# A change to a kernel

A Trainium2 kernel in raw Bass. Each change is traced through the code before it is run; then its result is given, and at the end why.

## The inputs

From the reference program:

~~~python
kernel_name = 'mk_adaln_d2_jaxref_r8_7abfa1'
~~~

The reference program's inputs, by name, type and shape:

~~~text
L0_attn_x: float32 [1, 1024, 256]
L0_attn_Wq: float32 [256, 256]
L0_attn_bq: float32 [256]
L0_attn_Wk: float32 [256, 256]
L0_attn_bk: float32 [256]
L0_attn_Wv: float32 [256, 256]
L0_attn_bv: float32 [256]
L0_attn_Wg: float32 [256, 256]
L0_attn_bg: float32 [256]
L0_attn_Wo: float32 [256, 256]
L0_attn_bo: float32 [256]
L0_ffn_gate_W_packed: int32 [2048, 128]
L0_ffn_gate_scales: float32 [2048, 8]
L0_ffn_up_W_packed: int32 [2048, 128]
L0_ffn_up_scales: float32 [2048, 8]
L0_ffn_down_W_packed: int32 [256, 1024]
L0_ffn_down_scales: float32 [256, 64]
L0_c: float32 [1, 256]
L0_wmod: float32 [256, 1536]
L1_attn_Wq: float32 [256, 256]
L1_attn_bq: float32 [256]
L1_attn_Wk: float32 [256, 256]
L1_attn_bk: float32 [256]
L1_attn_Wv: float32 [256, 256]
L1_attn_bv: float32 [256]
L1_attn_Wo: float32 [256, 256]
L1_attn_bo: float32 [256]
L1_ffn_ln1_w: float32 [256]
L1_ffn_ln2_w: float32 [256]
L1_ffn_Wq: float32 [256, 256]
L1_ffn_Wk: float32 [256, 256]
L1_ffn_Wv: float32 [256, 256]
L1_ffn_Wo: float32 [256, 256]
L1_ffn_A: float32 [256, 16]
L1_ffn_B: float32 [16, 1024]
L1_ffn_W_in_base: float32 [1024, 256]
L1_ffn_W_up_base: float32 [1024, 256]
L1_ffn_W_down: float32 [256, 1024]
L1_c: float32 [1, 256]
L1_wmod: float32 [256, 1536]
~~~

## The kernel

This version passes the check below. Parts that the changes do not touch are left out, as marked.

~~~python
from contextlib import ExitStack
import numpy as np
import concourse.bass as bass
from concourse import mybir
ALU = mybir.AluOpType
ACT = mybir.ActivationFunctionType
AX = mybir.AxisListType.X
F32 = mybir.dt.float32
F32R = mybir.dt.float32r
BF16 = mybir.dt.bfloat16
I32 = mybir.dt.int32
U16 = mybir.dt.uint16
P = 128
T = 1024
D = 256
H = 16
DH = D // H
NT = T // P
KC = D // P
HALF = 512
NH = T // HALF
CHUNK = 64
F0, F1 = 2048, 1024
FC = (F0 // P, F1 // P)
FC_BASE = (0, F0 // P)
R = 16
VW = P + 8
# ... lines 28 to 43 left out
STEPS = [(blk, g, c, kt) for blk, (g, c) in enumerate(BLOCKS) for kt in range(4 * c + 4)]
# ... lines 45 to 47 left out
def p2_cols(c, kt):
    q0 = max(kt * P, c * HALF)
# ... lines 50 to 56 stand in the diff
def attention_order():
    hop = 200.0
# ... lines 59 to 79 left out
        i, half = divmod(scores, 2)
# ... lines 81 to 92 left out
        blk, _, c, kt = STEPS[values]
# ... lines 94 to 110 left out
        t, _, what = min(now, key=lambda x: x[1]) if now else min(choice)
# ... lines 112 to 157 left out
def build(nc, a, out):
    ctx = ExitStack()
    with ctx:
        def sb(name, shape, dt=F32):
            return ctx.enter_context(nc.sbuf_tensor(name, shape, dt))
        def sem(name):
            return ctx.enter_context(nc.semaphore(name))
        def overlay(*groups):
            made, most, size = [], 0, {F32: 4, F32R: 4, I32: 4, BF16: 2, U16: 2}
            for group in groups:
                with ExitStack() as e:
                    made.append([e.enter_context(nc.sbuf_tensor(*x)) for x in group])
                most = max(most, sum(int(np.prod(x[1][1:])) * size[x[2]] for x in group))
            sb("hold_" + groups[0][0][0], [P, most // 4], F32)
            return made
# ... lines 173 to 177 left out
        hT = sb("hT", [P, KC, T])
        h_hi = sb("h_hi", [P, KC, T], F32R)
        h_lo = sb("h_lo", [P, KC, T], F32R)
        (w_hi, w_lo), (attT2,), (parts2,) = overlay(
            [("w_hi", [P, KC, 1024], F32R), ("w_lo", [P, KC, 1024], F32R)],
            [("attT", [P, KC, T], F32)],
# ... lines 184 to 199 stand in the diff
            [("packed_", [P, 3 * F0], I32), ("v1", [P, NT, 2, VW], F32), ("g", [P, NT, D], F32),
             ("qT", [P, KC, T], F32), ("cum", [P, 2, 2, 2, VW], F32), ("km", [P, 2, 2, VW], F32), ("b0", [P, 4 * D], F32R)],
# ... lines 202 to 216 stand in the diff
        vec = sb("vec", [P, 7, KC])
        vrow = sb("vrow", [7 * KC, P])
# ... lines 219 to 221 left out
        gate = sb("gate", [P, 2, 12])
        gtmp = sb("gtmp", [P, 3, 2, 12])
        gbo = sb("gbo", [P, 2, KC])
        gate16 = sb("gate16", [P, KC])
# ... lines 226 to 231 left out
        ident = sb("ident", [P, P])
        identb = sb("identb", [P, P], BF16)
        ones = sb("ones", [P, P])
        bd = sb("bd", [P, VW])
# ... lines 236 to 248 left out
        woa = sb("woa", [P, KC, 96])
        b_raw = sb("b_raw", [P, F1])
# ... lines 251 to 257 stand in the diff
            wt_hi wt_lo
            ln_stats ln_mv ln_ve ln_sd ln_rs ln_xn ln_t ln_f ln_hi ln_hl
            pj vj qk_b v_b g_b rp_t1 rp_t2 rp_add el_ex el_f sg
            q_t q_e kv kmd cu oc cd cr ca att_w
            att_t at_e wo_m ysem bt x_upd
# ... lines 263 to 268 left out
        S = {n: sem(n) for n in names}
        block = ctx.enter_context(nc.Block())
        @block.sync
        def _(sp):
            def load(dst, src, s):
                sp.dma_start(dst, src).then_inc(S[s], 16)
            xin = a["L0_attn_x"].rearrange("o (t p) d -> p (o t) d", p=P)
            load(x[:, 0:4, :], xin[:, 0:4, :], "ld_x0")
# ... lines 277 to 290 stand in the diff
            load(rope_s[:, :, :, :], a["rope_sin"].rearrange("p (l t d) -> p l t d", l=2, t=NT), "ld_rope")
            load(wmod0[:, :, 512:1536], wm0[:, :, 512:1536], "ld_wmod0b")
# ... lines 293 to 296 left out
            for i, n in enumerate("qkvo"):
                load(raw[:, i], a[f"L1_attn_W{n}"].rearrange("(o p) k -> p o k", p=P), "ld_raw1")
            load(a_nat[:, :, :], a["L1_ffn_A"].rearrange("(o p) r -> p o r", p=P), "ld_a")
# ... lines 300 to 316 stand in the diff
                load(raw[:, i], a[f"L1_ffn_W{n}"].rearrange("(o p) k -> p o k", p=P), "ld_raw2")
            def parts_out(l, half, dt):
                for is_k in range(2):
                    w2 = 2 * dt + is_k
                    tok = slice(half * HALF, (half + 1) * HALF)
                    sp.wait_ge(S["sp_l"], 8 * l + 4 * half + w2 + 1)
                    sp.dma_start(scr[w2, :, :, tok], part_sets[l][w2][:, :, tok]).then_inc(S[f"pw{dt}"], 16)
            def spread(l, half, dt):
                tok = slice(half * HALF, (half + 1) * HALF)
# ... lines 326 to 363 left out
        def _(pe):
            def mm3(dst, st_hi, st_lo, mv_hi, mv_lo, first, last):
                pe.matmul(dst, st_hi, mv_hi, start=first, stop=False)
                pe.matmul(dst, st_hi, mv_lo, start=False, stop=False)
                return pe.matmul(dst, st_lo, mv_hi, start=False, stop=last)
            def layer_norm(n, half):
                pe.wait_ge(S["ln_xn"], 8 * n + 4 * half + 4)
                for dt in range(KC):
                    u = 2 * half + dt
                    for j in range(4):
                        m = pe.transpose(bank[u][:, j * P:(j + 1) * P],
                                         xn[:, 4 * half + j, dt * P:(dt + 1) * P], ident[:, :])
                    m.then_inc(S["ln_t"], 1)
            def token_major(t, dst, c0, c1, bias=None):
                for kc in range(KC):
# ... lines 379 to 385 stand in the diff
                for dt in range(KC):
                    if k == 0 and half == 1:
                        pe.wait_ge(S["at_e"], dt + 1)
# ... lines 389 to 399 left out
            def update(r, half):
                pe.wait_ge(S["ysem"], 4 * r + 2 * half + 2)
                for v in range(2 * half, 2 * half + 2):
                    if v >= 2:
                        pe.wait_ge(S["x_upd"], 4 * r + v - 1)
                    for j in range(2 * v, 2 * v + 2):
                        for dt in range(KC):
                            m = pe.transpose(bank[6 + v % 2][:, j % 2 * D + dt * P:j % 2 * D + (dt + 1) * P],
# ... lines 408 to 419 stand in the diff
                if N:
                    pe.wait_ge(S["gl_s"], N)
# ... lines 422 to 428 stand in the diff
                        pe.wait_ge(S["mm_ok"], half + 1)
                    m = pe.matmul(bank[4][:, :], b_hi[0:96, i * P:(i + 1) * P], m_hi[0:96, tok],
                                  start=False, stop=True)
# ... lines 432 to 459 stand in the diff
            pe.wait_ge(S["ld_vec"], 16 * 7)
            pe.transpose(bank[4][:, 0:7 * KC], vrow[:, :], ident[0:7 * KC, 0:7 * KC]).then_inc(S["vec_t"], 1)
            def modulation(wmod, l, b, to, j):
                for kc in range(KC):
# ... lines 464 to 475 stand in the diff
                if t:
                    pe.wait_ge(S["q_e"], t)
                for dt in range(KC):
# ... lines 479 to 495 stand in the diff
                for f in range(2):
                    for r in range(2):
                        c = 2 * t + r
                        rows = slice(CHUNK * r, CHUNK * (r + 1))
                        m = pe.matmul(bank[1][rows, f * VW:(f + 1) * VW],
# ... lines 501 to 507 stand in the diff
                t = s - 2
                if s < NT:
                    pe.wait_ge(S["ln_hl"], 2 * (s // 4) + 2)
                    if s >= 2:
                        pe.wait_ge(S["qk_b"], s - 1)
# ... lines 513 to 529 stand in the diff
                    token_major(s, bank[5 + 2 * (s % 2)][:, :], 512, 1024, b0).then_inc(S["vj"], 1)
# ... lines 531 to 534 left out
                if 3 <= s < 6:
# ... lines 536 to 540 left out
                    if s == 5:
                        m.then_inc(S["mod_mm"], 1)
                if s == 7:
                    pe.wait_ge(S["mod_cp"], 2)
                if t >= 0:
                    out_pair(t)
# ... lines 547 to 564 stand in the diff
            pe.wait_ge(S["wt_lo"], 7)
            pe.wait_ge(S["wt_hi"], 9)
# ... lines 567 to 574 left out
            for w in range(8):
# ... lines 576 to 579 left out
                for j in range(4):
                    c0 = is_k * D + dt * P
# ... lines 582 to 711 left out
            for half in range(2):
                pe.wait_ge(S["h_ok"], 2 * half + 2)
                tok = slice(half * HALF, (half + 1) * HALF)
# ... lines 715 to 718 left out
            for half in range(2):
                pe.wait_ge(S["at_e"], 8 + 2 * half + 2)
                for kc in range(KC):
                    m = pe.matmul(bank[2 + half][0:96, :], woa[:, kc, :],
                                  attT[2][:, kc, half * HALF:(half + 1) * HALF], start=kc == 0, stop=kc == KC - 1)
# ... lines 724 to 736 stand in the diff
                elif i == 9:
                    act.wait_ge(S["ld_raw2"], 64)
                    act.wait_ge(S["pw1"], 16 * 4)
                src = raw0[:, i] if i < 5 else raw[:, (i - 5) % 4]
                act.copy(dst[:, :, off:off + D], src).then_inc(S["wt_hi"], 1)
            def layer_norm_std(n, half):
                act.wait_ge(S["ln_ve"], 2 * n + half + 1)
                act.activation(sd[:, 4 * half:4 * half + 4], ve[:, 4 * half:4 * half + 4], ACT.Sqrt
                               ).then_inc(S["ln_sd"], 1)
            def layer_norm_mod(n, half):
                l, second = divmod(n, 2)
                act.wait_ge(S["mod_ok"], (1, 2, 3, 3)[n])
                for dt in range(KC):
                    u = 2 * half + dt
                    act.wait_ge(S["ln_t"], 4 * n + u + 1)
                    act.activation(hT[:, dt, half * HALF:(half + 1) * HALF], bank[u][:, :], ACT.Identity,
                                   scale=onep[:, l, 6 * second + 2 + dt:6 * second + 3 + dt],
                                   bias=mod[:, l, 6 * second + dt:6 * second + dt + 1]).then_inc(S["ln_f"], 1)
# ... lines 755 to 770 left out
                                   scale=gate[:, k, 4 + dt:5 + dt], bias=gbo[:, k, dt:dt + 1]).then_inc(S["ysem"], 1)
# ... lines 772 to 799 left out
            def attention(l):
                act.activation(sd[:, 0:1], minus1[:, :], ACT.Exp)
                for what, i, *at in ORDER:
# ... lines 803 to 826 left out
                    elif what == "copy":
# ... lines 828 to 830 left out
                            act.wait_ge(S["ot"], n - 1)
# ... lines 832 to 872 stand in the diff
            for s in range(NT + 2):
                t = s - 2
                if s < NT:
                    act.wait_ge(S["pj"], s + 1)
                    act.copy(qk[:, s, :], bank[4 + 2 * (s % 2)][:, :]).then_inc(S["qk_b"], 1)
# ... lines 878 to 889 left out
                if s < NT:
                    act.wait_ge(S["vj"], s + 1)
                    vg = bank[5 + 2 * (s % 2)]
                    act.copy(v1[:, s, :, 0:P], vg[:, 0:D].rearrange("p (f k) -> p f k", f=2)).then_inc(S["v_b"], 1)
                    act.copy(g[:, s, :], vg[:, D:2 * D]).then_inc(S["g_b"], 1)
                if s == 4:
                    act.wait_ge(S["g_b"], 5)
# ... lines 897 to 913 stand in the diff
            v_copy(0)
# ... lines 915 to 936 left out
            for u in range(4):
                half, dt = divmod(u, 2)
                act.wait_ge(S["a_f"], u + 1)
                act.copy(h_hi[:, dt, half * HALF:(half + 1) * HALF], t2[:, u % 2, :]).then_inc(S["a_hi_s"], 1)
            split(1)
            v_copy(1)
            attention(1)
# ... lines 944 to 958 stand in the diff
            def weight_lo(i, off):
                dve.wait_ge(S["wt_hi"], i + 1)
                src = raw0[:, i] if i < 5 else raw[:, (i - 5) % 4]
                dve.tensor_tensor(w_lo[:, :, off:off + D], src, w_hi[:, :, off:off + D].bitcast(F32),
                                  ALU.subtract).then_inc(S["wt_lo"], 1)
# ... lines 964 to 977 left out
            def layer_norm(n, half):
                tiles = slice(4 * half, 4 * half + 4)
                dve.wait_ge(S["ln_sd"], 2 * n + half + 1)
                dve.reciprocal(rs[:, tiles], sd[:, tiles]).then_inc(S["ln_rs"], 1)
                dve.wait_ge(S["ln_rs"], 2 * n + half + 1)
                for t in range(4 * half, 4 * half + 4):
                    dst, src = xn[:, t, :], x[:, t, :]
                    if n == 1:
                        dst, src = dst.rearrange("p (c j) -> p j c", c=KC), src.rearrange("p (j c) -> p j c", c=KC)
                    dve.tensor_scalar(dst, src, mv[:, t, 0:1], rs[:, t:t + 1],
                                      ALU.subtract, ALU.mult).then_inc(S["ln_xn"], 1)
            def high_low(n, half):
                tok = slice(half * HALF, (half + 1) * HALF)
                for dt in range(KC):
                    dve.wait_ge(S["ln_f"], 4 * n + 2 * half + dt + 1)
                    dve.tensor_copy(h_hi[:, dt, tok], hT[:, dt, tok]).then_inc(S["ln_hi"], 1)
                for dt in range(KC):
                    dve.wait_ge(S["ln_hi"], 4 * n + 2 * half + dt + 1)
                    dve.tensor_tensor(h_lo[:, dt, tok], hT[:, dt, tok], h_hi[:, dt, tok].bitcast(F32),
                                      ALU.subtract).then_inc(S["ln_hl"], 1)
            def modulation_copy(i, l, b, at, c0, c1):
                dve.wait_ge(S["mod_mm"], i + 1)
                dve.tensor_copy(mod[:, l, c0:c1], bank[b][:, at:at + c1 - c0]).then_inc(S["mod_cp"], 1)
            def modulation_first():
                modulation_copy(0, 0, 5, 0, 0, 4)
# ... lines 1003 to 1009 stand in the diff
                dve.tensor_scalar(gtmp[:, 1, l, :], mod[:, l, :], -1.0, None, ALU.mult).then_inc(S["mod_1"], 1)
# ... lines 1011 to 1040 left out
            def update(r, half):
                dve.wait_ge(S["ln_xn"], 8 * (r + 1))
                for v in range(2 * half, 2 * half + 2):
                    dve.wait_ge(S["bt"], 4 * r + v + 1)
                    dve.tensor_tensor(x[:, 2 * v:2 * v + 2, :], bank[6 + v % 2][:, :].rearrange("p (t d) -> p t d", t=2),
                                      x[:, 2 * v:2 * v + 2, :], ALU.add).then_inc(S["x_upd"], 1)
# ... lines 1047 to 1147 left out
            def dequantise_value(i):
# ... lines 1149 to 1156 left out
                dve.wait_ge(S["dq"], 5 * i + 5)
                dve.tensor_tensor(nib[:, :], dbl[:, :].bitcast(U16), sgn[:, :], ALU.bitwise_or
# ... lines 1159 to 1170 stand in the diff
                for n in range(units):
                    N = 2 * FC_BASE[f] + n
                    dve.wait_ge(S["gl_s"], N + 1)
                    dve.wait_ge(S["u_m"], N + 1)
# ... lines 1175 to 1198 stand in the diff
            dve.memset(v1[:, :, :, P:VW], 1.0)
            def elu_add(t):
                dve.wait_ge(S["el_ex"], t + 1)
                dve.scalar_tensor_tensor(qk[:, t, :], t1[:, t % 2, :], 1.0, qk[:, t, :], ALU.min, ALU.max
# ... lines 1203 to 1222 stand in the diff
                    dve.wait_ge(S["cr"], t)
                b = bank[1][:, 0:2 * VW].rearrange("p (f e) -> p f e", f=2)
                dve.tensor_scalar(rc[:, 0, :, :], b[:, :, P:VW], 1e-6, None, ALU.add).then_inc(S["cd"], 1)
            def reciprocals(t):
                dve.wait_ge(S["cd"], t + 1)
                if t:
                    dve.wait_ge(S["ca"], t)
# ... lines 1230 to 1240 left out
            for s in range(NT + 2):
# ... lines 1242 to 1253 left out
                    normalise(t)
                if s == 6:
# ... lines 1256 to 1262 stand in the diff
            layer_norm_var(1, 0)
# ... lines 1264 to 1282 stand in the diff
                update(1, half)
# ... lines 1284 to 1321 left out
                    scaled_low(u - 1, "a_hi_s", "ln_hl")
# ... lines 1323 to 1328 stand in the diff
                dve.scalar_tensor_tensor(t2[0:96, half, :], t1[0:96, half, :], 0.1, bank[half][0:96, :],
                                         ALU.mult, ALU.mult).then_inc(S["mm_f"], 1)
                dve.wait_ge(S["mm_f"], half + 1)
                tok = slice(half * HALF, (half + 1) * HALF)
                dve.tensor_copy(m_hi[0:96, tok], t2[0:96, half, :]).then_inc(S["mm_h"], 1)
                dve.wait_ge(S["mm_h"], half + 1)
# ... lines 1335 to 1349 stand in the diff
            pool.memset(tri[:, :], 0.0).then_inc(S["idz"], 1)
            pool.wait_ge(S["idz"], 3)
            pool.affine_select(out=ident[:, :], in_=ident[:, :], compare_op=ALU.not_equal, fill=1.0, base=0,
# ... lines 1353 to 1360 stand in the diff
            pool.affine_select(out=bd[:, P:VW], in_=bd[:, P:VW], compare_op=ALU.is_ge, fill=0.0, base=0,
                               pattern=[[-DH, 8]], channel_multiplier=1).then_inc(S["idz"], 1)
# ... lines 1363 to 1371 left out
            def rope_sin(l, t):
# ... lines 1373 to 1375 left out
                for i in range(2):
# ... lines 1377 to 1379 left out
                    else:
                        v = [z.rearrange("p (h two j) -> p h two j", h=2 * H, two=2) for z in (t2[:, t % 2, :], qk[:, t, :])]
                        s = rope_s[:, l, t, :].rearrange("p (two j) -> p two j", two=2)[:, i, :]
# ... lines 1383 to 1393 stand in the diff
                pool.wait_ge(S["ca"], t + 1)
                pool.tensor_tensor(att[:, t, :], att[:, t, :], g[:, t, :], ALU.mult).then_inc(S["att_w"], 1)
# ... lines 1396 to 1407 left out
            def mlp(f):
                def scaled(i):
# ... lines 1410 to 1414 left out
                    pool.tensor_tensor(
# ... lines 1416 to 1418 left out
                        ALU.mult)
# ... lines 1420 to 1431 stand in the diff
                    if N >= 2:
# ... lines 1433 to 1440 stand in the diff
            pool.wait_ge(S["rp_t2"], 16)
            pool.memset(kr[PARTS_ROWS:PARTS_ROWS + 3, :, :, :].bitcast(F32),
# ... lines 1443 to 1513 left out
~~~

## The check

Each version is built for the chip and then run in the instruction-level simulator with its race detector on. The run must end, and the outputs must be finite and agree with the reference within bounds. A version can fail by a data race, a semaphore race, a deadlock, NaN or inf, wrong values, a read of memory that it has not written, or a refusal by the build. The simulator fills memory that was never written with NaN and refuses most reads of bytes that still belong to an earlier tile.

## Change 1, to the kernel above

~~~diff
--- before.py
+++ after.py
@@ -50,7 +50,10 @@
     return q0, (c + 1) * HALF - q0
 def is_diag(c, kt):
     return kt // 4 == c
-MOD0, MOD1 = 400, 420
+MOD0 = 400
+UNITS = [[(0, 0)] + [x for i in range(1, n) for x in ((i, 0), (i - 1, 1))] + [(n - 1, 1)] for n in FC]
+FREE = [[u.index((i, 1)) + 1 for i in range(n)] for u, n in zip(UNITS, FC)]
+RING_W = 3
 AT_BANK = ((4, 5, 4, 5), (6, 7, 0, 1), (6, 7, 0, 1))
 WO_BANK = ((6, 7, 2, 3), (2, 3, 4, 5))
 RING = 3
@@ -184,16 +187,16 @@
             [("parts2", [P, 2, 3, T], BF16)])
         attT = (hT, hT, attT2)
         woT = [sb(f"woT{i}", [P, KC, D]) for i in range(2)]
-        (wmod0, raw0), (wmod1,), (scale,), (parts, vp), (b_hi, m_hi) = overlay(
+        (wmod0, raw0), (wmod1,), (_, scale), (parts, vp), (b_hi, m_hi) = overlay(
             [("wmod0", [P, KC, 1536], F32), ("raw0", [P, 5, KC, D], F32)],
             [("wmod1", [P, KC, 1536], F32)],
-            [("scale", [P, 4, 6 * P], F32)],
+            [("wmod1_", [P, KC, 1536], F32), ("scale", [P, 4, 6 * P], F32)],
             [("parts", [P, 2, 3, T], BF16), ("vp", [P, NT, H, 32], F32)],
             [("b_hi", [P, F1], F32R), ("m_hi", [P, T], F32R)])
         raw = sb("raw", [P, 4, KC, D])
-        ((packed, wf_hi, wf_lo, wd, nib, sgn, dbl, r16, gl, it, it_hi, it_lo), (_, v1, g, qT, cum, km, b0), (nat,),
+        ((packed, wf_hi2, wf_lo2, wd, nib, sgn, dbl, r16, gl, it, it_hi, it_lo), (_, v1, g, qT, cum, km, b0), (nat,),
          (qr, kr)) = overlay(
-            [("packed", [P, 3 * F0], I32), ("wf_hi", [P, 2, 6 * P], F32R), ("wf_lo", [P, 2, 6 * P], F32R),
+            [("packed", [P, 3 * F0], I32), ("wf_hi2", [P, 2, 6 * P], F32R), ("wf_lo2", [P, 2, 6 * P], F32R),
              ("wd", [P, 2, 6 * P], F32), ("nib", [P, 6 * P], U16), ("sgn", [P, 6 * P], U16),
              ("dbl", [P, 6 * P], BF16), ("r16", [P, 4 * P], U16), ("gl", [P, 2, HALF], F32),
              ("it", [P, 2, HALF], F32), ("it_hi", [P, 2, HALF], F32R), ("it_lo", [P, 2, HALF], F32R)],
@@ -202,15 +205,18 @@
             [("nat", [P, 3 * F0], F32)],
             [("qr", [P, NH, H, HALF], BF16), ("kr", [P, NH, H, HALF], BF16)])
         nat3 = nat[:, :].rearrange("p (m x) -> p m x", m=3)
-        (qk,), (pt,), (parts3,) = overlay([("qk", [P, NT, 2 * D], F32)], [("pt", [P, 4, 2, HALF], F32)],
-                                          [("parts3", [P, 2, 3, T], BF16)])
+        (qk,), (pt,), (parts3,), (wf_hi1, wf_lo1) = overlay(
+            [("qk", [P, NT, 2 * D], F32)], [("pt", [P, 4, 2, HALF], F32)], [("parts3", [P, 2, 3, T], BF16)],
+            [("wf_hi1", [P, 6 * P], F32R), ("wf_lo1", [P, 6 * P], F32R)])
+        wf_hi = [wf_hi2[:, 0, :], wf_hi2[:, 1, :], wf_hi1[:, :]]
+        wf_lo = [wf_lo2[:, 0, :], wf_lo2[:, 1, :], wf_lo1[:, :]]
         part_sets = [[parts[:, 0], parts[:, 1], other[:, 0], other[:, 1]] for other in (parts2, parts3)]
         t1 = sb("t1", [P, 2, HALF])
         t2 = sb("t2", [P, 2, HALF])
         osb = t1
         (b0_raw,), (rb,) = overlay(
             [("b0_raw", [P, 4 * D], F32)], [("rb", [P, T], F32)])
-        ones_r = sb("ones_r", [64, P], F32R)
+        ones_r = sb("ones_r", [P, P], F32R)
         bqk1 = sb("bqk1", [P, 2 * D])
         rope_c = sb("rope_c", [P, 2, NT, DH])
         rope_s = sb("rope_s", [P, 2, NT, DH])
@@ -251,7 +257,7 @@
         psum = ctx.enter_context(nc.psum_tensor("psum", [P, 8, HALF], F32))
         bank = [psum[:, i, :] for i in range(8)]
         scr = nc.dram_tensor("parts_scratch", [4, P, 3, T], BF16, kind="Internal").ap()
-        names = """ld_x0 ld_x1 ld_vec ld_wmod0 ld_wmod0b ld_raw0 ld_b0 b0_zero b0_ok ld_bias ld_rope ld_packed ld_wmod1
+        names = """ld_x0 ld_x1 ld_vec ld_wmod0 ld_wmod0b ld_raw0q ld_raw0k ld_raw0v ld_raw0g ld_raw0o ld_b0 b0_zero b0_ok ld_bias ld_rope ld_packed ld_wmod1
             ld_raw1 ld_raw2 ld_a ld_b
             idz ident_ok const_ok vp_ones kr_ones a_rep_ok b_zero
             silu_c mod_mm mod_cp mod_1 mod_2 mod_ok vec_t vec_ok nib_ok
@@ -277,14 +283,14 @@
             load(x[:, 4:8, :], xin[:, 4:8, :], "ld_x1")
             for i, n in enumerate(["L0_c", "L1_c"]):
                 load(vrow[2 * i:2 * i + 2, :], a[n].rearrange("o (c p) -> (o c) p", p=P), "ld_vec")
+            sp.wait_ge(S["b0_zero"], 1)
+            load(b0_raw[0:64:32, :], a["L0_attn_bias"].partition_broadcast(2), "ld_b0")
             for i, n in enumerate(["L0_attn_bo", "L1_attn_bv", "L1_attn_bo", "L1_ffn_ln1_w", "L1_ffn_ln2_w"]):
                 load(vrow[4 + 2 * i:6 + 2 * i, :], a[n].rearrange("(c p) -> c p", p=P), "ld_vec")
             wm0 = a["L0_wmod"].rearrange("(c p) n -> p c n", p=P)
             load(wmod0[:, :, 0:512], wm0[:, :, 0:512], "ld_wmod0")
-            sp.wait_ge(S["b0_zero"], 1)
-            load(b0_raw[0:64:32, :], a["L0_attn_bias"].partition_broadcast(2), "ld_b0")
             for i, n in enumerate("qkvgo"):
-                load(raw0[:, i], a[f"L0_attn_W{n}"].rearrange("(o p) k -> p o k", p=P), "ld_raw0")
+                load(raw0[:, i], a[f"L0_attn_W{n}"].rearrange("(o p) k -> p o k", p=P), f"ld_raw0{n}")
             load(bqk1[:, 0:D], a["L1_attn_bq"].partition_broadcast(P), "ld_bias")
             load(bqk1[:, D:2 * D], a["L1_attn_bk"].partition_broadcast(P), "ld_bias")
             load(rope_c[:, :, :, :], a["rope_cos"].rearrange("p (l t d) -> p l t d", l=2, t=NT), "ld_rope")
@@ -300,17 +306,23 @@
             sp.wait_ge(S["b_zero"], 1)
             for i in range(3):
                 load(b_raw[32 * i:32 * i + R, :], a["L1_ffn_B"], "ld_b")
-            sp.wait_ge(S["mod_mm"], 2)
-            load(wmod1[:, :, :], a["L1_wmod"].rearrange("(c p) n -> p c n", p=P), "ld_wmod1")
-            sp.wait_ge(S["mod_mm"], 4)
-            for j in range(FC[0] // 2):
+            def scales(j):
                 if j >= 4:
                     sp.wait_ge(S["w_sc"], 2 * (j - 4) + 2)
                 for m, n in enumerate(["gate", "up"]):
                     load(scale[:, j % 4, m * D:(m + 1) * D],
-                         a[f"L0_ffn_{n}_scales"][:, j * D:(j + 1) * D].unsqueeze(1).to_broadcast([8, 16, D]), f"ld_scale{j % 4}")
+                         a[f"L0_ffn_{n}_scales"][:, j * D:(j + 1) * D].unsqueeze(1).to_broadcast([8, 16, D]),
+                         f"ld_scale{j % 4}")
                 load(scale[:, j % 4, 2 * D:3 * D],
                      a["L0_ffn_down_scales"][8 * j:8 * j + 8, :].unsqueeze(1).to_broadcast([8, 16, D]), f"ld_scale{j % 4}")
+            sp.wait_ge(S["wt_hi"], 5)
+            sp.wait_ge(S["wt_lo"], 4)
+            for j in range(4):
+                scales(j)
+            sp.wait_ge(S["mod_mm"], 2)
+            load(wmod1[:, :, :], a["L1_wmod"].rearrange("(c p) n -> p c n", p=P), "ld_wmod1")
+            for j in range(4, FC[0] // 2):
+                scales(j)
             sp.wait_ge(S["wt_hi"], 9)
             sp.wait_ge(S["wt_lo"], 7)
             for i, n in enumerate("qkvo"):
@@ -379,7 +391,7 @@
                     m = mm3(dst, h_hi[:, kc, t * P:(t + 1) * P], h_lo[:, kc, t * P:(t + 1) * P],
                             w_hi[:, kc, c0:c1], w_lo[:, kc, c0:c1], kc == 0, kc == KC - 1 and bias is None)
                 if bias is not None:
-                    m = pe.matmul(dst, ones_r[0:33, :], bias[0:33, c0:c1], start=False, stop=True)
+                    m = pe.matmul(dst, ones_r[:, :], bias[:, c0:c1], start=False, stop=True)
                 return m
             def attention_transposes(k, half):
                 pe.wait_ge(S["att_w"], 8 * k + (4 * half + 4 if k == 0 else 8))
@@ -408,12 +420,10 @@
                                              y[:, half, dt, j % 4 * P:(j % 4 + 1) * P], ident[:, :])
                     m.then_inc(S["bt"], 1)
             def mlp_in(f, n):
-                i, half = divmod(n, 2)
+                i, half = UNITS[f][n]
                 N = 2 * FC_BASE[f] + n
-                b = i % 2
+                w_hi_, w_lo_ = wf_hi[(FC_BASE[f] + i) % RING_W], wf_lo[(FC_BASE[f] + i) % RING_W]
                 if f == 0 and i == 0:
-                    if half == 1:
-                        layer_norm(1, 1)
                     pe.wait_ge(S["ln_hl"], 4 + 2 * half + 2)
                 if half == 0:
                     pe.wait_ge(S["wf_l"], 2 * (FC_BASE[f] + i + 1))
@@ -422,7 +432,7 @@
                 tok = slice(half * HALF, (half + 1) * HALF)
                 for kc in range(KC):
                     w = slice(kc * P, (kc + 1) * P)
-                    m = mm3(bank[4][:, :], wf_hi[:, b, w], wf_lo[:, b, w], h_hi[:, kc, tok], h_lo[:, kc, tok],
+                    m = mm3(bank[4][:, :], w_hi_[:, w], w_lo_[:, w], h_hi[:, kc, tok], h_lo[:, kc, tok],
                             kc == 0, kc == KC - 1 and f == 0)
                 if f == 1:
                     if i == 0:
@@ -432,28 +442,32 @@
                 m.then_inc(S["g_m"], 1)
                 if N:
                     pe.wait_ge(S["it_s"], N)
-                if f == 0 and n == 0:
-                    pe.wait_ge(S["mod_cp"], 4)
+                else:
+                    pe.wait_ge(S["mod_cp"], 3)
                 for kc in range(KC):
                     w = slice(2 * P + kc * P, 2 * P + (kc + 1) * P)
-                    m = mm3(bank[5][:, :], wf_hi[:, b, w], wf_lo[:, b, w], h_hi[:, kc, tok], h_lo[:, kc, tok],
+                    m = mm3(bank[5][:, :], w_hi_[:, w], w_lo_[:, w], h_hi[:, kc, tok], h_lo[:, kc, tok],
                             kc == 0, kc == KC - 1)
                 m.then_inc(S["u_m"], 1)
             def mlp_down(f, n):
-                i, half = divmod(n, 2)
+                i, half = UNITS[f][n]
                 N = 2 * FC_BASE[f] + n
-                b = i % 2
+                w_hi_, w_lo_ = wf_hi[(FC_BASE[f] + i) % RING_W], wf_lo[(FC_BASE[f] + i) % RING_W]
                 pe.wait_ge(S["it_l"], N + 1)
                 for dt in range(KC):
                     w = slice(4 * P + dt * P, 4 * P + (dt + 1) * P)
-                    m = mm3(bank[2 * half + dt][:, :], wf_hi[:, b, w], wf_lo[:, b, w],
+                    m = mm3(bank[2 * half + dt][:, :], w_hi_[:, w], w_lo_[:, w],
                             it_hi[:, N % 2, :], it_lo[:, N % 2, :], i == 0, i == FC[f] - 1)
                 m.then_inc(S["fdn"], 1)
             def mlp(f):
                 units = 2 * FC[f]
                 for n in range(units + 1):
+                    if f == 0 and n == 2:
+                        layer_norm(1, 1)
                     if n < units:
                         mlp_in(f, n)
+                    else:
+                        update(2 * f + 1, 0)
                     if n >= 1:
                         mlp_down(f, n - 1)
             pe.wait_ge(S["ident_ok"], 2)
@@ -464,12 +478,12 @@
                     m = pe.matmul(bank[b][:, to:to + 1], wmod[:, kc, j * P:(j + 1) * P], silc[:, l, kc:kc + 1],
                                   start=kc == 0, stop=kc == KC - 1)
                 return m
+            layer_norm(0, 0)
             pe.wait_ge(S["silu_c"], 1)
             pe.wait_ge(S["ld_wmod0"], 16)
             for j in range(4):
                 m = modulation(wmod0, 0, 5, j, j)
             m.then_inc(S["mod_mm"], 1)
-            layer_norm(0, 0)
             layer_norm(0, 1)
             def q_transpose(t):
                 pe.wait_ge(S["el_f"], t + 1)
@@ -479,17 +493,16 @@
                     m = pe.transpose(bank[0][:, dt * P:(dt + 1) * P], qk[:, t, dt * P:(dt + 1) * P], ident[:, :])
                 m.then_inc(S["q_t"], 1)
             def kv_sums(t):
-                if t == 1:
-                    pe.wait_ge(S["cu"], 1)
-                elif t > 1:
-                    pe.wait_ge(S["kmd"], t - 1)
+                if t:
+                    pe.wait_ge(S["kmd"], t)
                 for f in range(2):
-                    cols, keys = slice(f * VW, (f + 1) * VW), slice(D + f * P, D + (f + 1) * P)
-                    pe.matmul(bank[2][:, cols], qk[0:CHUNK, t, keys], v1[0:CHUNK, t, f, :], start=True, stop=True)
-                    m = pe.matmul(bank[3][:, cols], qk[:, t, keys], v1[:, t, f, :], start=True, stop=True)
+                    for r in range(2):
+                        rows = slice(CHUNK * r, CHUNK * (r + 1))
+                        m = pe.matmul(bank[2 + r][:, f * VW:(f + 1) * VW],
+                                      qk[rows, t, D + f * P:D + (f + 1) * P], v1[rows, t, f, :], start=True, stop=True)
                 m.then_inc(S["kv"], 1)
             def out_pair(t):
-                pe.wait_ge(S["cu"], t + 1)
+                pe.wait_ge(S["cu"], 2 * t + 2)
                 pe.wait_ge(S["q_e"], t + 1)
                 if t:
                     pe.wait_ge(S["ca"], t)
@@ -501,7 +514,7 @@
                                       qT[:, f, c * CHUNK:(c + 1) * CHUNK], cum[:, t % 2, r, f, :], start=True, stop=True)
                 m.then_inc(S["oc"], 1)
             pe.wait_ge(S["mod_cp"], 1)
-            pe.wait_ge(S["wt_lo"], 4)
+            pe.wait_ge(S["wt_lo"], 2)
             pe.wait_ge(S["b0_ok"], 3)
             pe.wait_ge(S["const_ok"], 1)
             for s in range(NT + 2):
@@ -513,17 +526,14 @@
                     token_major(s, bank[4 + 2 * (s % 2)][:, :], 0, 512, b0).then_inc(S["pj"], 1)
                 if s == NT:
                     attention_transposes(0, 0)
-                    pe.wait_ge(S["ld_wmod1"], 16)
-                    pe.wait_ge(S["ca"], t)
-                    for j in range(6):
-                        m = modulation(wmod1, 1, 1, MOD1 + j, j)
-                    m.then_inc(S["mod_mm"], 1)
                 if t >= 0:
                     if t == 0:
                         pe.wait_ge(S["ln_f"], 4)
                     q_transpose(t)
                     kv_sums(t)
                 if s < NT:
+                    if s == 0:
+                        pe.wait_ge(S["wt_lo"], 4)
                     if s >= 2:
                         pe.wait_ge(S["v_b"], s - 1)
                         pe.wait_ge(S["g_b"], s - 1)
@@ -547,18 +557,18 @@
             update(0, 0)
             attention_transposes(0, 1)
             for dt in range(KC):
-                pe.wait_ge(S["cu"], 8)
+                pe.wait_ge(S["kmd"], 8)
                 out_projection(0, 1, dt)
-            for j in range(6, 12):
+            pe.wait_ge(S["q_e"], 8)
+            pe.wait_ge(S["ca"], 8)
+            layer_norm(1, 0)
+            update(0, 1)
+            pe.wait_ge(S["at_e"], 4)
+            pe.wait_ge(S["ld_wmod1"], 16)
+            for j in range(12):
                 m = modulation(wmod1, 1, 5, j, j)
             m.then_inc(S["mod_mm"], 1)
-            update(0, 1)
-            pe.wait_ge(S["q_e"], 8)
-            pe.wait_ge(S["ca"], 8)
-            pe.wait_ge(S["mod_cp"], 3)
-            layer_norm(1, 0)
             mlp(0)
-            update(1, 0)
             update(1, 1)
             layer_norm(2, 0)
             layer_norm(2, 1)
@@ -724,13 +734,12 @@
                 m.then_inc(S["z_m"], 1)
             pe.wait_ge(S["bst"], 2)
             mlp(1)
-            for half in range(2):
-                update(3, half)
+            update(3, 1)
         @block.scalar
         def _(act):
             def weight_hi(i, dst, off):
-                if i == 0:
-                    act.wait_ge(S["ld_raw0"], 80)
+                if i < 5:
+                    act.wait_ge(S[f"ld_raw0{'qkvgo'[i]}"], 16)
                 elif i == 5:
                     act.wait_ge(S["ld_raw1"], 64)
                     act.wait_ge(S["vj"], 8)
@@ -832,41 +841,58 @@
                         act.copy(osb[:, n % 2, :], bank[3][:, :]).then_inc(S["ob"], 1)
             def mlp_weights_hi(f, i):
                 n = FC_BASE[f] + i
-                if n >= 2:
-                    act.wait_ge(S["fdn"], 2 * (n - 1))
+                if i >= RING_W:
+                    act.wait_ge(S["fdn"], 2 * FC_BASE[f] + FREE[f][i - RING_W])
+                elif f:
+                    act.wait_ge(S["fdn"], 2 * FC[0])
                 if f == 0:
                     act.wait_ge(S["w_sc"], i + 1)
                     src = wd[:, i % 2, :].rearrange("p (m k) -> p m k", k=D)
                 else:
                     act.wait_ge(S[f"nat{i}"], 48)
                     src = nat3[:, :, i * D:(i + 1) * D]
-                act.copy(wf_hi[:, i % 2, :].rearrange("p (m k) -> p m k", k=D), src).then_inc(S["wf_h"], 2)
+                act.copy(wf_hi[n % RING_W].rearrange("p (m k) -> p m k", k=D), src).then_inc(S["wf_h"], 2)
             def mlp(f, func):
                 units = 2 * FC[f]
-                for n in range(units + 1):
+                for n in range(units):
                     N = 2 * FC_BASE[f] + n
-                    if n < units:
-                        act.wait_ge(S["g_m"], N + 1)
-                        if N >= 2:
-                            act.wait_ge(S["it_s"], N - 1)
-                        act.activation(gl[:, N % 2, :], bank[4][:, :], func, scale=(4.0, 1.0)[f]).then_inc(S["gl_s"], 1)
-                        act.wait_ge(S["it_s"], N + 1)
-                        if N >= 2:
-                            act.wait_ge(S["fdn"], N - 1)
-                        act.copy(it_hi[:, N % 2, :], it[:, N % 2, :]).then_inc(S["it_h"], 1)
-                    if n % 2 == 0 and n // 2 + 1 < FC[f]:
-                        mlp_weights_hi(f, n // 2 + 1)
+                    act.wait_ge(S["g_m"], N + 1)
+                    if N >= 2:
+                        act.wait_ge(S["it_s"], N - 1)
+                    act.activation(gl[:, N % 2, :], bank[4][:, :], func, scale=(4.0, 1.0)[f]).then_inc(S["gl_s"], 1)
+                    if n == units - 1:
+                        mlp_out(f, 0)
+                    act.wait_ge(S["it_s"], N + 1)
+                    if N >= 2:
+                        act.wait_ge(S["fdn"], N - 1)
+                    act.copy(it_hi[:, N % 2, :], it[:, N % 2, :]).then_inc(S["it_h"], 1)
+                    if n % 2 == 0 and n // 2 + 2 < FC[f]:
+                        mlp_weights_hi(f, n // 2 + 2)
                     if f == 0 and n in (3, 5, 7, 9):
                         i = 5 + (n - 3) // 2
                         weight_hi(i, woT[1] if i == 8 else w_hi, (i - 5) % 3 * D)
+                mlp_out(f, 1)
+            def mlp_out(f, half):
+                for dt in range(KC):
+                    u = 2 * half + dt
+                    if f == 0:
+                        act.wait_ge(S["fdn"], 2 * FC[0] - 2 * (1 - half))
+                        act.activation(y[:, half, dt, :], bank[u][:, :], ACT.Identity, scale=gate16[:, dt:dt + 1]
+                                       ).then_inc(S["ysem"], 1)
+                    else:
+                        act.wait_ge(S["fs"], u + 1)
+                        act.activation(y[:, half, dt, :], hT[:, dt, half * HALF:(half + 1) * HALF],
+                                       ACT.Identity, scale=gate[:, 1, 10 + dt:11 + dt]).then_inc(S["ysem"], 1)
+            layer_norm_std(0, 0)
             act.wait_ge(S["vec_t"], 1)
             act.copy(vec[:, :, :], bank[4][:, 0:7 * KC].rearrange("p (i c) -> p i c", c=KC)).then_inc(S["vec_ok"], 1)
             act.wait_ge(S["vec_ok"], 1)
             act.activation(silc[:, :, :], vec[:, 0:2, :], ACT.Silu).then_inc(S["silu_c"], 1)
-            layer_norm_std(0, 0)
+            layer_norm_std(0, 1)
+            for i in range(2):
+                weight_hi(i, w_hi, i * D)
             layer_norm_mod(0, 0)
-            layer_norm_std(0, 1)
-            for i in range(4):
+            for i in range(2, 4):
                 weight_hi(i, w_hi, i * D)
             layer_norm_mod(0, 1)
             weight_hi(4, woT[0], 0)
@@ -897,17 +923,14 @@
                     act.activation(g[:, 0:5, :], g[:, 0:5, :], ACT.Sigmoid).then_inc(S["sg"], 1)
             projected(0, 0)
             attention_out(0, 1)
+            layer_norm_std(1, 0)
             projected(0, 1)
+            layer_norm_mod(1, 0)
             mlp_weights_hi(0, 0)
-            for half in range(2):
-                layer_norm_std(1, half)
-                layer_norm_mod(1, half)
+            layer_norm_std(1, 1)
+            mlp_weights_hi(0, 1)
+            layer_norm_mod(1, 1)
             mlp(0, ACT.Gelu_apprx_tanh)
-            for u in range(4):
-                half, dt = divmod(u, 2)
-                act.wait_ge(S["fdn"], 2 * FC[0] - 1 + half)
-                act.activation(y[:, half, dt, :], bank[u][:, :], ACT.Identity,
-                               scale=gate16[:, dt:dt + 1]).then_inc(S["ysem"], 1)
             for half in range(2):
                 layer_norm_std(2, half)
                 layer_norm_mod(2, half)
@@ -944,15 +967,11 @@
             for half in range(2):
                 attention_out(2, half)
             mlp_weights_hi(1, 0)
+            mlp_weights_hi(1, 1)
             for half in range(2):
                 act.wait_ge(S["z_m"], half + 1)
                 act.activation(t1[0:96, half, :], bank[2 + half][0:96, :], ACT.Tanh).then_inc(S["z_ok"], 1)
             mlp(1, ACT.Silu)
-            for u in range(4):
-                half, dt = divmod(u, 2)
-                act.wait_ge(S["fs"], u + 1)
-                act.activation(y[:, half, dt, :], hT[:, dt, half * HALF:(half + 1) * HALF],
-                               ACT.Identity, scale=gate[:, 1, 10 + dt:11 + dt]).then_inc(S["ysem"], 1)
         @block.vector
         def _(ve_):
             dve = ve_
@@ -1003,7 +1022,7 @@
                 dve.wait_ge(S["mod_cp"], 1)
                 dve.tensor_scalar(onep[:, 0, 0:4], mod[:, 0, 0:4], 1.0, None, ALU.add).then_inc(S["mod_ok"], 1)
             def modulation_rest(l):
-                dve.wait_ge(S["mod_cp"], 2 * l + 2)
+                dve.wait_ge(S["mod_cp"], l + 2)
                 dve.wait_ge(S["ln_f"], 4)
                 dve.tensor_scalar(onep[:, l, :], mod[:, l, :], 1.0, None, ALU.add)
                 dve.tensor_scalar(gtmp[:, 0, l, :], mod[:, l, :], 0.0, 2.0, ALU.is_ge, ALU.mult)
@@ -1159,12 +1178,10 @@
                                   ).then_inc(S["nib_ok"], 1)
             def mlp_weights_lo(f, i):
                 n = FC_BASE[f] + i
-                if n >= 2:
-                    dve.wait_ge(S["fdn"], 2 * (n - 1))
                 src = wd[:, i % 2, :].rearrange("p (m k) -> p m k", k=D) if f == 0 else nat3[:, :, i * D:(i + 1) * D]
                 dve.wait_ge(S["wf_h"], 2 * n + 2)
-                dve.tensor_tensor(wf_lo[:, i % 2, :].rearrange("p (m k) -> p m k", k=D), src,
-                                  wf_hi[:, i % 2, :].bitcast(F32).rearrange("p (m k) -> p m k", k=D),
+                dve.tensor_tensor(wf_lo[n % RING_W].rearrange("p (m k) -> p m k", k=D), src,
+                                  wf_hi[n % RING_W].bitcast(F32).rearrange("p (m k) -> p m k", k=D),
                                   ALU.subtract).then_inc(S["wf_l"], 2)
             def mlp(f):
                 units = 2 * FC[f]
@@ -1175,24 +1192,42 @@
                     if N >= 2:
                         dve.wait_ge(S["it_l"], N - 1)
                     dve.tensor_tensor(it[:, N % 2, :], bank[5][:, :], gl[:, N % 2, :], ALU.mult).then_inc(S["it_s"], 1)
-                    if n % 2 == 0 and n // 2 + 1 < FC[f]:
-                        mlp_weights_lo(f, n // 2 + 1)
-                    if f == 0 and n // 2 + 2 < FC[f]:
-                        (dequantise_bits, dequantise_value)[n % 2](n // 2 + 2)
+                    if n % 2 == 0 and n // 2 + 2 < FC[f]:
+                        mlp_weights_lo(f, n // 2 + 2)
+                    if f == 0 and n // 2 + 3 < FC[f]:
+                        (dequantise_bits, dequantise_value)[n % 2](n // 2 + 3)
                     if f == 0 and n in (6, 8, 10):
                         weight_lo(5 + (n - 6) // 2, (n - 6) // 2 * D)
+                    if f == 0 and n == units - 2:
+                        dve.wait_ge(S["w_sc"], FC[0])
+                        dve.memset(vp[:, :, :, DH:2 * DH], 1.0).then_inc(S["vp_ones"], 1)
+                    if f == 1 and n == units - 2:
+                        residual(0)
+            def residual(half):
+                for dt in range(KC):
+                    u = 2 * half + dt
+                    dve.wait_ge(S["fdn"], 2 * (FC[0] + FC[1]) - 2 * (1 - half))
+                    tok = slice(half * HALF, (half + 1) * HALF)
+                    dve.tensor_tensor(hT[:, dt, tok], bank[u][:, :], hT[:, dt, tok], ALU.add).then_inc(S["fs"], 1)
             dve.memset(ones[:, :], 1.0)
             for v in range(2):
                 layer_norm_stats(0, v)
             layer_norm_var(0, 0)
             layer_norm(0, 0)
+            dve.wait_ge(S["ld_b0"], 16)
+            dve.tensor_copy(b0[:, :], b0_raw[:, :]).then_inc(S["b0_ok"], 1)
+            dve.wait_ge(S["b0_ok"], 2)
+            dve.tensor_tensor(b0[32:33, :], b0_raw[32:33, :], b0[32:33, :].bitcast(F32), ALU.subtract
+                              ).then_inc(S["b0_ok"], 1)
             for v in range(2, 4):
                 layer_norm_stats(0, v)
             layer_norm_var(0, 1)
+            layer_norm(0, 1)
+            for i in range(2):
+                weight_lo(i, i * D)
             modulation_first()
-            layer_norm(0, 1)
             high_low(0, 0)
-            for i in range(4):
+            for i in range(2, 4):
                 weight_lo(i, i * D)
             high_low(0, 1)
             dve.wait_ge(S["ld_rope"], 32)
@@ -1203,20 +1238,22 @@
                                          ).then_inc(S["el_f"], 1)
             def prefix(t):
                 dve.wait_ge(S["kv"], t + 1)
+                if t:
+                    dve.wait_ge(S["cu"], 2 * t)
+                dve.tensor_tensor(km[:, :, :, :], psum[:, 2:4, 0:2 * VW].rearrange("p r (f e) -> p r f e", f=2),
+                                  bd[:, :].unsqueeze(1).unsqueeze(1).to_broadcast([P, 2, 2, VW]), ALU.mult
+                                  ).then_inc(S["kmd"], 1)
+                dve.wait_ge(S["kmd"], t + 1)
                 if t >= 2:
-                    dve.wait_ge(S["cu"], t)
-                dve.tensor_tensor(km[:, :, :, :] if t else cum[:, 0, :, :, :],
-                                  psum[:, 2:4, 0:2 * VW].rearrange("p r (f e) -> p r f e", f=2),
-                                  bd[:, :].unsqueeze(1).unsqueeze(1).to_broadcast([P, 2, 2, VW]), ALU.mult
-                                  ).then_inc(S["kmd" if t else "cu"], 1)
+                    dve.wait_ge(S["oc"], t - 1)
                 if t:
-                    dve.wait_ge(S["kmd"], t)
-                    dve.wait_ge(S["cu"], t)
-                    if t >= 2:
-                        dve.wait_ge(S["oc"], t - 1)
-                    dve.tensor_tensor(cum[:, t % 2, :, :, :], km[:, :, :, :],
-                                      cum[:, (t - 1) % 2, 1, :, :].unsqueeze(1).to_broadcast([P, 2, 2, VW]), ALU.add
+                    dve.tensor_tensor(cum[:, t % 2, 0, :, :], km[:, 0, :, :], cum[:, (t - 1) % 2, 1, :, :], ALU.add
                                       ).then_inc(S["cu"], 1)
+                else:
+                    dve.tensor_copy(cum[:, 0, 0, :, :], km[:, 0, :, :]).then_inc(S["cu"], 1)
+                dve.wait_ge(S["cu"], 2 * t + 1)
+                dve.tensor_tensor(cum[:, t % 2, 1, :, :], km[:, 1, :, :], cum[:, t % 2, 0, :, :], ALU.add
+                                  ).then_inc(S["cu"], 1)
             def denominators(t):
                 dve.wait_ge(S["oc"], t + 1)
                 if t:
@@ -1256,7 +1293,6 @@
                     modulation_copy(1, 0, 1, MOD0 + 4, 4, 12)
                 if s == 7:
                     modulation_rest(0)
-            modulation_copy(2, 1, 1, MOD1, 0, 6)
             update(0, 0)
             for v in range(2):
                 layer_norm_stats(1, v)
@@ -1264,19 +1300,22 @@
             dve.wait_ge(S["ld_packed"], 48)
             dve.wait_ge(S["att_w"], 8)
             dequantise_bits(0)
+            layer_norm(1, 0)
             dequantise_value(0)
             update(0, 1)
-            layer_norm(1, 0)
+            high_low(1, 0)
             for v in range(2, 4):
                 layer_norm_stats(1, v)
             layer_norm_var(1, 1)
             mlp_weights_lo(0, 0)
-            high_low(1, 0)
+            modulation_copy(2, 1, 5, 0, 0, 12)
             layer_norm(1, 1)
-            modulation_copy(3, 1, 5, 6, 6, 12)
             dequantise_bits(1)
+            dequantise_value(1)
+            mlp_weights_lo(0, 1)
             high_low(1, 1)
-            dequantise_value(1)
+            dequantise_bits(2)
+            dequantise_value(2)
             modulation_rest(1)
             mlp(0)
             for half in range(2):
@@ -1323,6 +1362,7 @@
             split(1)
             attention(1)
             mlp_weights_lo(1, 0)
+            mlp_weights_lo(1, 1)
             for half in range(2):
                 dve.wait_ge(S["ha_m"], half + 1)
                 dve.wait_ge(S["z_ok"], half + 1)
@@ -1335,15 +1375,12 @@
                 dve.tensor_tensor(m_hi[64:96, tok], t2[64:96, half, :], m_hi[64:96, tok].bitcast(F32), ALU.subtract
                                   ).then_inc(S["mm_ok"], 1)
             mlp(1)
-            for u in range(4):
-                half, dt = divmod(u, 2)
-                dve.wait_ge(S["fdn"], 2 * (FC[0] + FC[1]) - 1 + half)
-                tok = slice(half * HALF, (half + 1) * HALF)
-                dve.tensor_tensor(hT[:, dt, tok], bank[u][:, :], hT[:, dt, tok], ALU.add).then_inc(S["fs"], 1)
+            residual(1)
             for half in range(2):
                 update(3, half)
         @block.gpsimd
         def _(pool):
+            pool.memset(b0_raw[:, :], 0.0).then_inc(S["b0_zero"], 1)
             pool.memset(ident[:, :], 0.0).then_inc(S["idz"], 1)
             pool.memset(bd[:, :], 1.0).then_inc(S["idz"], 1)
             pool.memset(minus1[:, :], -1.0)
@@ -1353,8 +1390,7 @@
                                pattern=[[-1, P]], channel_multiplier=1).then_inc(S["ident_ok"], 1)
             pool.wait_ge(S["ident_ok"], 1)
             pool.tensor_scalar(identb[:, :], ident[:, :], 1.0, None, ALU.mult).then_inc(S["ident_ok"], 1)
-            pool.memset(b0_raw[0:64, :], 0.0).then_inc(S["b0_zero"], 1)
-            pool.tensor_scalar(ones_r[:, :], ident[0:64, :], 0.0, 1.0, ALU.mult, ALU.add).then_inc(S["b0_ok"], 1)
+            pool.tensor_scalar(ones_r[:, :], ident[:, :], 0.0, 1.0, ALU.mult, ALU.add).then_inc(S["b0_ok"], 1)
             blocks = bd[:, 0:P].rearrange("p (h d) -> p h d", d=DH)
             pool.affine_select(out=blocks, in_=blocks, compare_op=ALU.is_ge, fill=0.0, base=0,
                                pattern=[[-DH, 8], [0, DH]], channel_multiplier=1).then_inc(S["idz"], 1)
@@ -1383,11 +1419,6 @@
                     q = pool.tensor_tensor(v[0][:, :, i, :], v[1][:, :, 1 - i, :],
                                            s.unsqueeze(1).to_broadcast([P, 2 * H, DH // 2]), ALU.mult)
                 q.then_inc(S["rp_t2"], 1)
-            pool.wait_ge(S["ld_b0"], 16)
-            pool.tensor_scalar(b0[0:33, :], b0_raw[0:33, :], 1.0, None, ALU.mult).then_inc(S["b0_ok"], 1)
-            pool.wait_ge(S["b0_ok"], 2)
-            pool.tensor_tensor(b0[32:33, :], b0_raw[32:33, :], b0[32:33, :].bitcast(F32), ALU.subtract
-                               ).then_inc(S["b0_ok"], 1)
             pool.wait_ge(S["ld_rope"], 32)
             def gated(t):
                 pool.wait_ge(S["sg"], 1 + (t >= 5))
@@ -1420,12 +1451,8 @@
                     pool.tensor_tensor(wd[:, i % 2, 2 * D:3 * D], nib[:, 2 * D:3 * D].bitcast(BF16), sc[:, 2 * D:3 * D],
                                        ALU.mult).then_inc(S["w_sc"], 1)
                 if f == 0:
-                    scaled(0)
-                    scaled(1)
-                    pool.wait_ge(S["mod_mm"], 4)
-                    pool.wait_ge(S["wt_hi"], 5)
-                    pool.wait_ge(S["wt_lo"], 4)
-                    pool.memset(vp[:, :, :, :], 1.0).then_inc(S["vp_ones"], 1)
+                    for i in range(3):
+                        scaled(i)
                 for n in range(2 * FC[f]):
                     N = 2 * FC_BASE[f] + n
                     pool.wait_ge(S["it_h"], N + 1)
@@ -1433,8 +1460,8 @@
                         pool.wait_ge(S["fdn"], N - 1)
                     pool.tensor_tensor(it_lo[:, N % 2, :], it[:, N % 2, :], it_hi[:, N % 2, :].bitcast(F32),
                                        ALU.subtract).then_inc(S["it_l"], 1)
-                    if n % 2 == 1 and f == 0 and n // 2 + 2 < FC[f]:
-                        scaled(n // 2 + 2)
+                    if n % 2 == 1 and f == 0 and n // 2 + 3 < FC[f]:
+                        scaled(n // 2 + 3)
             mlp(0)
             for t in range(NT):
                 rope_sin(1, t)
~~~

### Trace

1. Diff, in order:
- Constants: MOD1 goes; UNITS, FREE and RING_W=3 come.
- Overlays: `scale` moves behind a `wmod1_` pad; `wf_hi2/lo2` plus `wf_hi1/lo1`, the latter over `qk`/`pt`/`parts3`; `ones_r` is [128,128].
- SP: b0 load earlier, one `ld_raw0?` semaphore per weight, the first four groups of scale loads before wmod1.
- PE: bias matmul over 128 rows; mlp_in/mlp_down indexed by UNITS; `layer_norm(1, 1)` moves into mlp at n == 2; `update(.,0)` moves into mlp; kv_sums splits rows into banks 2/3; `cu` counts two per t; wmod1 modulation becomes one group in bank 5.
- ACT: per-weight waits, weights two ahead, `mlp_out`, new order around LN 1.
- DVE: b0 split, prefix chain, dequantise three ahead, `residual`, partial `vp` memset.
- Pool: early b0_raw memset, three `scaled`, `vp` memset removed.

2. Overlay bytes. wmod0 is 2*1536*4 = 12288 and raw0 5*2*256*4 = 10240, ending at 22528. `scale` takes 12288 to 24576. parts 12288 plus vp 16384 gives 28672, still the maximum, so no growth there. `wf_hi1/lo1` are 6144 bytes within 16384. `ones_r` becomes 512 bytes per partition on all 128 partitions, as it was.

3. Does `scale` overwrite raw0 too soon? SP waits `wt_hi` 5 and `wt_lo` 4. weight_hi(0..4) and weight_lo(0..3) are all the readers of raw0, so those two waits cover it. wmod1 lands on wmod0 after `mod_mm` 2, when both wmod0 groups have been read. `vp` is now written after `w_sc` 16, the last read of scale.

4. b0. Pool memsets all 128 rows of b0_raw, SP waits `b0_zero`, then loads rows 0 and 32. DVE waits `ld_b0` 16, copies all rows (b0_ok +1), and ones_r on Pool gives the other +1. `dve.wait_ge(S["b0_ok"], 2)` needs both, and the subtraction makes 3, which PE awaits. Each of the 128 contraction rows is written; 126 are zero.

5. Start-up order. ACT does std(0,0), vec, silc, std(0,1), weights 0 and 1, then mod(0,0), which needs mod_ok 1. DVE does LN(0,0), b0, stats, LN(0,1), weight_lo 0 and 1 (wt_hi 1, 2), then modulation_first, which needs mod_mm 1 from PE after LN(0,0). No cycle: ACT's weights 0 and 1 precede its mod_ok wait.

6. Prefix. At t=0: kmd 1, cu 1, cu 2; out_pair(0) waits cu 2. At t=1: kv_sums waits kmd 1; prefix waits cu 2, writes km, kmd 2, then cum row 0 gives cu 3 and row 1 gives cu 4; out_pair(1) waits 4. At t=7: cu 16, and out_pair waits 2*7+2 = 16. The r=0 and r=1 row halves go to banks 2 and 3, so two row tiles never share a bank, which the Trainium skill's PSUM page would forbid at one time.

7. Ring. UNITS[0] begins (0,0), (1,0), (0,1), (2,0), (1,1). FREE[0][0] is index 2 plus 1 = 3. ACT's hi(0,3) waits fdn 3, meaning units n=0,1,2 are down, and (0,1) is n=2. The slot is free then. For i=2, slot 2 lies on qk, whose last PE reads precede g_m 1 in PE order, and matmuls complete in order. For f=1, hi(1,1) uses slot 17%3 = 2, over pt, after attention_out(2, half).

8. Second layer norm of LN 1: who waits for whom? The ACT order is
`layer_norm_mod(1, 0)`, `mlp_weights_hi(0, 0)`, `layer_norm_std(1, 1)`, `mlp_weights_hi(0, 1)`, `layer_norm_mod(1, 1)`, `mlp(0, ...)`.
The last layer_norm_mod runs `act.wait_ge(S["ln_t"], 4 * n + u + 1)` with n=1, u=2, so ln_t >= 7. PE increments: LN(0,0) 2, LN(0,1) 4, LN(1,0) 6. Counts 7 and 8 come only from `layer_norm(1, 1)`.

9. Reaching that on PE, in mlp(0):
- n=0: mlp_in unit (0,0), N=0. Waits ln_hl 6 (high_low(1,0) supplies it), wf_l 2 and mod_cp 3. All arrive: DVE reaches weights_lo(0,0) and modulation_copy(2) without needing ln_t 7. g_m 1 and u_m 1 follow. No down yet.
- n=1: the `n == 2` test is false. mlp_in(0,1) is unit (1,0), N=1. It waits ln_hl 6, wf_l 4, then `if N: pe.wait_ge(S["gl_s"], N)`, so gl_s >= 1.
- n=2 would run layer_norm(1,1).

10. Who gives gl_s 1? Only `act.activation(gl[...]...).then_inc(S["gl_s"], 1)` at n=0 of ACT's mlp(0), which comes after `layer_norm_mod(1, 1)` in ACT's stream. ACT waits for ln_t 7; PE waits for gl_s 1 before it can issue the transposes for ln_t 7. Could a left-out line add gl_s? DVE and PE count it as exactly N+1 and N from N=0, so earlier increments would break the count. The old code called layer_norm(1,1) at unit (0, half 1), n=1, ahead of the gl_s wait, so that wait could be met.

11. Could another path release either side? Is wf_l 4 available at n=1? DVE gives it at weights_lo(0,1), after hi(0,1), which stands before the wait where ACT blocks. So PE does reach the gl_s wait and stays. DVE then stops in high_low(1,1) at ln_f 7, which comes from the blocked ACT. Pool stops at it_h 1 in its mlp loop, and SP soon at w_sc or wt_hi. Every queue is held.

12. Remaining places. mlp calls update(1,0) at n == units, with ysem supplied by mlp_out(0,0), which waits fdn 30. That is the count after mlp_down of n=29, while n=30 is (14,1) and n=31 is (15,1). Is (15,0) at index 29? The list is (0,0), then the pair (i,0), (i-1,1) at 2i-1 and 2i, so (15,0) is at 29. Half 0 is complete at fdn 30.

13. Weighing: layouts, ring counts and the prefix close. The PE/ACT cycle between ln_t 7 and gl_s 1 does not depend on timing and is met at the second MLP unit of layer 0, before any output. The forecast is a deadlock.

Verdict before the run: it deadlocks (chance of passing: 3 in 100).

### Result

The version deadlocked.

~~~text
DeadlockException: Deadlock detected!
simulate(): machine quiescent with 57 timeline(s) still parked — deadlock:
  core 0 I-107: parked on SemWait { wait: SyncWait { sync_type: semaphore, id: 227, ant_name: Some("w_sc"), wait_mode: sem_ge_imm, wait_value: Some(4), wait_reg: None }, receive_overhead_ns: 0 }
  core 0 I-4857: parked on SemWait { wait: SyncWait { sync_type: semaphore, id: 145, ant_name: Some("ln_t"), wait_mode: sem_ge_imm, wait_value: Some(7), wait_reg: None }, receive_overhead_ns: 8 }
  core 0 I-6512: parked on SemWait { wait: SyncWait { sync_type: semaphore, id: 146, ant_name: Some("ln_f"), wait_mode: sem_ge_imm, wait_value: Some(7), wait_reg: None }, receive_overhead_ns: 7 }
[cut]
~~~

## Trying a fix

Steps 8 to 11 found this fault. The printed park on `ln_t` 7 is ACT in `layer_norm_mod(1, 1)`, `ln_f` 7 is DVE in `high_low(1, 1)`, and `w_sc` 4 is SP at `scales(5)`. The list is cut before PE's expected `gl_s` 1.

~~~diff
--- before.py
+++ after.py
@@ -463,5 +463,5 @@
                 units = 2 * FC[f]
                 for n in range(units + 1):
-                    if f == 0 and n == 2:
+                    if f == 0 and n == 1:
                         layer_norm(1, 1)
                     if n < units:
~~~

At `n == 1` PE has waited for no `gl_s`, and DVE can supply `ln_xn` 16, so `ln_t` 7 and 8 release ACT and then `gl_s` 1. Banks 2 and 3 are free: `update(0, 1)` awaited `ysem` 4, and the first half 1 down product comes later, behind `ln_hl` 8. `w_sc` 4 follows from `scaled(3)`. The remaining risk is a hidden overlay race or count error in the reordered code, partly behind left-out lines. Chance of passing: 79 in 100.

The patched version passed the check.

The run confirms that calling `layer_norm(1, 1)` at `n == 1` cures the fault; the patched version was not run on a chip. No order beyond that call's place is added. What is given up is the plan to issue unit (1, 0)'s gate and up products and unit (0, 0)'s down products before these transposes. The forecast's counts hold: `update(0, 1)` awaits `ysem` 4, and the first half 1 down product follows `ln_hl` 8. No other printed call needs mending.

## Why change 1 failed

Two in-order streams each waited for an increment that lay later in the other, so no timing could release them. The rule follows from program order within a queue. Before the change, PE called `layer_norm(1, 1)` inside `mlp_in` for the second unit, ahead of that unit's `gl_s` wait, and this protected ACT's call before its mlp. These are plain semaphore waits, so a chip would hang too; the Trainium skill's hang page names an unsatisfiable set of waits as a cause.

The trace in hindsight. The forecast of a deadlock was right. Steps 8 to 10 decided it, and their deciding counts hold. Step 9 is false in one detail: at n = 1 the unit is (1, 0), and the `ln_hl` wait stands under `if f == 0 and i == 0:`, so PE does not wait `ln_hl` 6 there. It waits `wf_l` 4 and then `gl_s` 1, so the cycle is unchanged.

Step 11 is false in "Pool stops at it_h 1 in its mlp loop". Pool first runs `scaled(i)` for i = 0, 1, 2, and `dequantise_value(2)` stands after the blocked `high_low(1, 1)` on DVE. Pool therefore likely stops inside `scaled(2)`, with `w_sc` at 2; its wait is in left-out lines. Either 2 or 3 leaves SP short of 4.

The result settles step 11's open "w_sc or wt_hi" as `w_sc` 4. The passing run shows no second fault that the check can find, as step 13 judged of the layouts, ring counts and prefix.

To carry over. When a call with a handshake between engines is moved later on one queue, find the waits now ahead of it and check that their increments do not lie behind the partner engine's wait for that same call. Do this for each engine in the chain, here PE, ACT and DVE.
